# A change to a kernel

A Trainium2 kernel in raw Bass. Each change is traced through the code before it is run; then its result is given, and at the end why.

## The inputs

From the reference program:

~~~python
kernel_name = 'mk_adaln_d1_jaxref_r4_29a58e'
~~~

The reference program's inputs, by name, type and shape:

~~~text
L0_attn_x: float32 [16, 512, 256]
L0_attn_Wq: float32 [256, 256]
L0_attn_bq: float32 [256]
L0_attn_Wk: float32 [256, 256]
L0_attn_bk: float32 [256]
L0_attn_Wv: float32 [256, 256]
L0_attn_bv: float32 [256]
L0_attn_Wo: float32 [256, 256]
L0_attn_bo: float32 [256]
L0_ffn_signatures_raw: float32 [64, 256]
L0_ffn_knot_values: float32 [8]
L0_ffn_temperature: float32 [1]
L0_ffn_compress_w1: float32 [256, 64]
L0_ffn_compress_b1: float32 [64]
L0_ffn_compress_w2: float32 [64, 2]
L0_ffn_compress_b2: float32 [2]
L0_ffn_spline_w1: float32 [64, 2, 16]
L0_ffn_spline_b1: float32 [64, 16]
L0_ffn_spline_w2: float32 [64, 16, 1]
L0_ffn_spline_b2: float32 [64, 1]
L0_ffn_directions: float32 [64, 256]
L0_ffn_norm_gamma: float32 [256]
L0_ffn_norm_beta: float32 [256]
L0_ffn_output_scale: float32 [1]
L0_c: float32 [16, 256]
L0_wmod: float32 [256, 1536]
~~~

## The kernel

This version passes the check below. Parts that the changes do not touch are left out, as marked.

~~~python
from contextlib import ExitStack
import concourse.bass as bass
from concourse import mybir
F32 = mybir.dt.float32
F32R = mybir.dt.float32r
BF16 = mybir.dt.bfloat16
ALU = mybir.AluOpType
ACT = mybir.ActivationFunctionType
X = mybir.AxisListType.X
P = 128
EPS = 1e-5
TEMP_EPS = 1e-6
# ... lines 13 to 19 left out
class Chain:
    def __init__(self, sem, per):
        self.sem, self.per, self.n, self.i = sem, per, 0, 0
    def at(self, i):
        self.i = i
    def mark(self, ins):
        self.n = self.n % self.per + 1
        ins.then_inc(self.sem, 1)
    def wait(self, eng):
        eng.wait_ge(self.sem, self.per * self.i + self.n)
    def link(self, eng, ins):
        self.mark(ins)
        self.wait(eng)
def need(eng, sem, count):
    if isinstance(count, int) and count <= 0:
        return
    eng.wait_ge(sem, count)
def adaln_kernel(nc, ins, out):
    x_in, wq_in, wo_in = ins["L0_attn_x"], ins["L0_attn_Wq"], ins["L0_attn_Wo"]
    B, S, D = x_in.shape
    NT = S // P
    KC = D // P
    PAIRS = B // 2
    LAG = 2
    PT = 2 * NT
    NTILES = ins["L0_ffn_signatures_raw"].shape[0]
    K = ins["L0_ffn_knot_values"].shape[0]
    H = ins["L0_ffn_compress_w1"].shape[1]
    GRID = ins["L0_ffn_spline_b1"].shape[1]
    TPC = 8
    NCL = NTILES // TPC
    NCOMP = ins["L0_ffn_compress_w2"].shape[1]
# ... lines 52 to 54 left out
    GW = PAR + D
# ... lines 56 to 58 left out
    with ExitStack() as ctx:
        def sb(name, shape, dt=F32):
            return ctx.enter_context(nc.sbuf_tensor(name, shape, dt))
        def sem(name):
            return ctx.enter_context(nc.semaphore(name))
        banks = [ctx.enter_context(nc.psum_tensor(f"bank{i}", [P, 512], F32)) for i in range(8)]
# ... lines 65 to 67 left out
        attn_ps = banks[7]
# ... lines 69 to 92 left out
        w2_rows = sb("w2_rows", [P, H, NCOMP])
        b2_row = sb("b2_row", [P, NCOMP])
        knots = sb("knots", [P, K])
        knot_step = sb("knot_step", [P, K - 1])
        inv_temp = sb("inv_temp", [P, 1])
        out_scale = sb("out_scale", [P, 1])
        steps = sb("steps", [P, K])
        falling = sb("falling", [P, TPC])
        x_sb = [sb(f"x{s}", [P, NT, D]) for s in range(2)]
        st1 = sb("st1", [P, NT, 6])
        sum1, dif1, var1, guess1, newt1, rstd1, nmr1 = (
            sb(n, [P, NT]) for n in ("sum1", "dif1", "var1", "guess1", "newt1", "rstd1", "nmr1"))
# ... lines 105 to 108 left out
        ga_row = [sb(f"ga_row{s}", [P, D]) for s in range(2)]
# ... lines 110 to 116 left out
        rowsum = [sb(f"rowsum{s}", [P, NT]) for s in range(2)]
        rinv = sb("rinv", [P, NT])
        gated = [sb(f"gated{j}", [P, D]) for j in range(2)]
        x2 = [sb(f"x2_{s}", [P, NT, D]) for s in range(2)]
        st2 = sb("st2", [P, PT, 6])
        gb_row = [sb(f"gb_row{s}", [P, 2, D]) for s in range(2)]
        sum2, dif2, var2, guess2, newt2, rstd2, nmr2 = (
            sb(n, [P, PT]) for n in ("sum2", "dif2", "var2", "guess2", "newt2", "rstd2", "nmr2"))
        wide = sb("wide", [P, 4 * KC * S])
        xhat2 = wide[:, 0:PT * D].rearrange("p (t d) -> p t d", t=PT)
# ... lines 127 to 131 left out
        hid = sb("hid", [P, PT, H])
        w2prod = sb("w2prod", [P, PT, NCOMP, H])
        comp = sb("comp", [P, PT, NCOMP])
        cmp_t = sb("cmp_t", [P, PT, NCOMP])
        E8 = PT * TPC
# ... lines 137 to 143 stand in the diff
        picked = sb("picked", [P, PT, NTILES])
        onehot = sb("onehot", [P, PT, P], BF16)
        onehotT = sb("onehotT", [P, PT * P], F32R)
        gath = sb("gath", [P, PT, GW])
        sp0 = sb("sp0", [P, PT, GRID])
        sp1 = sb("sp1", [P, PT, GRID])
        mag = sb("mag", [P, PT])
        y = sb("y", [P, PT, D])
        st3 = sb("st3", [P, PT, 6])
        sum3, dif3, var3, guess3, newt3, rstd3, nmr3 = (
            sb(n, [P, PT]) for n in ("sum3", "dif3", "var3", "guess3", "newt3", "rstd3", "nmr3"))
        res = sb("res", [P, PT, D])
# ... lines 156 to 163 left out
        ln1_var, ln1_guess, ln1_ready = sem("ln1_var"), sem("ln1_guess"), sem("ln1_ready")
        xhat_ready = sem("xhat_ready")
# ... lines 166 to 177 left out
        probs_rdy = sem("probs_ready")
# ... lines 179 to 181 left out
        st2_rdy = sem("x2_stats_ready")
        gated_rdy = sem("gated_ready")
        x2_rdy = sem("x2_ready")
        ln2_var = sem("ln2_var")
        ln2_guess, ln2_ready = sem("ln2_guess"), sem("ln2_ready")
        xhat2_rdy = sem("xhat2_ready")
        h2t_done = sem("xhat2_turned")
# ... lines 189 to 191 left out
        fs_rdy = sem("ffn_scores_ready")
        bt_done = sem("h2_turned_back")
# ... lines 194 to 199 stand in the diff
        oht_done = sem("onehot_turned")
        oht_rdy = sem("onehotT_ready")
        ga_done = sem("gather_done")
# ... lines 203 to 208 stand in the diff
        act_guess2 = Chain(sem("act_chain_ln2"), 1)
        act_guess3 = Chain(sem("act_chain_ln3"), 1)
# ... lines 211 to 221 stand in the diff
        bq, bk, bv = (sb(n, [P, KC]) for n in ("bq", "bk", "bv"))
        bo2 = sb("bo2", [2, D])
# ... lines 224 to 229 left out
        sraw = sb("sraw", [NTILES, D])
        sraw8 = h2_tok[0:NCL, :, :]
        sq = sb("sq", [NTILES, D])
        sq8 = y[0:NCL, :, :]
# ... lines 234 to 240 left out
        def seq(p, s):
            return 2 * p + s
# ... lines 243 to 255 left out
        def _(sp):
            def col(a):
                return a.rearrange("(c p) -> p c", p=P)
            def row(a, n):
# ... lines 260 to 557 left out
        def _(act):
            A = nc.scalar.activation
# ... lines 560 to 563 left out
            G = GRID
# ... lines 565 to 577 left out
            def ln_guess(out_, var, ready, chain, i, signal):
                act.wait_ge(ready, i + 1)
                chain.link(act, A(out_, var, ACT.Ln))
                A(out_, out_, ACT.Exp, scale=-0.5).then_inc(signal, 1)
# ... lines 582 to 587 left out
            def a_xhat(p, s, t):
                b = seq(p, s)
                act.wait_ge(ln1_ready, b + 1)
                need(act, xt_done, KC * b)
                A(xhat[:, t, :], x_sb[s][:, t, :], ACT.Identity, bias=nmr1[:, t:t + 1],
                  scale=rstd1[:, t:t + 1]).then_inc(xhat_ready, 1)
            @step
            def a_evict(p, s, c):
# ... lines 596 to 598 left out
                A(h_full[:, c, :], turn_ps[TURN[f"XT{s}{c}"]][:, :], ACT.Identity,
                  bias=sa_col[:, c, bass.ds(b, 1)], scale=ca_col[:, c, bass.ds(b, 1)]).then_inc(h_ready, 1)
            @step
            def b_g(p, s, c):
                b = seq(p, s)
                act.wait_ge(g_done, KC * b + c + 1)
                need(act, scores_done, NT * b)
                A(g_hi[:, c, :], mix_ps[MIX[f"G{s}{c}"]][:, :], ACT.Identity,
                  bias=g_bias[:, c:c + 1]).then_inc(g_hi_rdy, 1)
            @step
            def b_v(p, s, t):
                b = seq(p, s)
                act.wait_ge(vproj_done, NT * b + t + 1)
                need(act, pv_done, NT * (b - 1))
                A(v_sb[s][:, t, :], mix_ps[MIX[f"V{s}{t}"]][:, 0:VW], ACT.Identity).then_inc(v_ready, 1)
            @step
            def b_abs(p, s, t):
# ... lines 616 to 621 stand in the diff
            def b_exp(p, s, t):
                b, w = seq(p, s), (t + 1) * P
                act.wait_ge(rowmax, NT * b + t + 1)
                need(act, pt_done, NT * b + t - 1)
                if t == 0:
                    need(act, gated_rdy, NT * (b - 1))
                A(probs[t % 2][:, 0:w], absc[t % 2][:, 0:w], ACT.Exp, bias=negmax[:, t:t + 1],
                  accum_out=rowsum[s][:, t:t + 1]).then_inc(probs_rdy, 1)
            @step
            def b_pt(p, s, t):
                b, w = seq(p, s), (t + 1) * P
                act.wait_ge(pt_done, NT * b + t + 1)
                need(act, pv_done, NT * b + t - 1)
                A(probsT[t % 2][:, 0:w], turn_ps[TURN[f"PT{s}{t}"]][:, 0:w], ACT.Identity).then_inc(pt_rdy, 1)
            @step
# ... lines 637 to 648 stand in the diff
                b = seq(p, s)
                act.wait_ge(h2t_done, 2 * KC * p + u + 1)
                need(act, h2_lo_rdy, 2 * KC * (p - 1) + u + 1)
                need(act, bt_done, NT * (p - 1) + 2 * (s + 1))
                A(h2_full[:, s, m, :], turn_ps[TURN[f"H2T{u}"]][:, :], ACT.Identity,
                  bias=sb_col[:, m, bass.ds(b, 1)], scale=cb_col[:, m, bass.ds(b, 1)]).then_inc(h2_rdy, 1)
            @step
            def c_fs(p, u):
                n_ = min(3, PT - 3 * u)
                act.wait_ge(fs_done, 3 * p + u + 1)
                need(act, onehot_rdy, p)
                need(act, pregelu, p)
                A(fs[:, 3 * u:3 * u + n_, :].rearrange("p t f -> p (t f)"), mix_ps[MIX[f"FS{u}"]][:, 0:n_ * FW],
                  ACT.Identity).then_inc(fs_rdy, 1)
            @step
            def c_back(p, u):
                act.wait_ge(bt_done, NT * p + u + 1)
                need(act, y_sem, PT * (p - 1) + 2 * (u + 1))
                A(h2_tok[:, 2 * u:2 * u + 2, :].rearrange("p t d -> p (t d)"), mix_ps[MIX[f"BT{u}"]][:, :],
                  ACT.Identity).then_inc(h2_tok_rdy, 1)
            @step
            def c_exp_cl(p):
                act.wait_ge(zc_rdy, p + 1)
                A(z_cl[:, :], z_cl[:, :], ACT.Exp, scale=-1.0).then_inc(ec_rdy, 1)
            @step
            def c_exp_lo(p):
                act.wait_ge(zl_rdy, p + 1)
                A(z_lo[:, :], z_lo[:, :], ACT.Exp, scale=-1.0).then_inc(el_rdy, 1)
            @step
            def c_gelu(p):
                act.wait_ge(pregelu, p + 1)
                A(hid[:, :, :], hid[:, :, :], ACT.Gelu).then_inc(gelu_rdy, 1)
            @step
            def c_tanh(p):
                act.wait_ge(pretanh, p + 1)
                need(act, y_sem, PT * (p - 1) + 1)
                A(comp[:, :, :], cmp_t[:, :, :], ACT.Tanh).then_inc(tanh_rdy, 1)
                nc.scalar.preload_act_table_set("natural_log_exp_and_others")
            @step
            def c_onehot(p, u):
                act.wait_ge(oht_done, 2 * p + u + 1)
                need(act, ga_done, PT * (p - 1) + NT * (u + 1))
                A(onehotT[:, u * S:(u + 1) * S], turn_ps[TURN[f"OHT{u}"]][:, :].bitcast(BF16)[:, 0:S],
                  ACT.Identity).then_inc(oht_rdy, 1)
            @step
            def c_gath(p, t):
                act.wait_ge(ga_done, PT * p + t + 1)
                need(act, y_sem, PT * (p - 1) + t + 1)
                A(gath[:, t, :], mix_ps[MIX[f"GA{t}"]][:, 0:GW], ACT.Identity).then_inc(gath_rdy, 1)
# ... lines 698 to 702 left out
            def c_yhat(p, t):
                act.wait_ge(ln3_ready, p + 1)
                A(y[:, t, :], y[:, t, :], ACT.Identity, bias=nmr3[:, t:t + 1],
                  scale=rstd3[:, t:t + 1]).then_inc(yhat_rdy, 1)
            act.wait_ge(s_dve, DVE_SETUP)
            def superstep(k):
# ... lines 709 to 712 left out
                b_v(k - 1, 0, 2)
# ... lines 714 to 723 stand in the diff
                c_h2(k - 2, 0)
# ... lines 725 to 728 left out
                a_xhat(k - 1, 1, 1)
# ... lines 730 to 739 stand in the diff
                b_pt(k - 1, 0, 1)
# ... lines 741 to 803 left out
        def _(pool):
            gp = nc.gpsimd
            n = [0]
            def link(ins_):
                n[0] += 1
                ins_.then_inc(s_pool, 1)
                pool.wait_ge(s_pool, n[0])
# ... lines 811 to 824 left out
            def split_h(p, s, c):
                pool.wait_ge(h_hi_rdy, KC * seq(p, s) + c + 1)
                gp.tensor_tensor(h_lo[s][:, c, :], h_full[:, c, :], h_hi[s][:, c, :].bitcast(F32),
                                 ALU.subtract).then_inc(h_lo_rdy, 1)
            @step
            def mask(p, s, t):
                pool.wait_ge(absc_ready, NT * seq(p, s) + t + 1)
                d = absc[t % 2][:, t * P:(t + 1) * P]
                gp.tensor_tensor(d, d, causal[:, :], ALU.add).then_inc(masked, 1)
            @step
            def residual(p, s, t):
# ... lines 836 to 841 stand in the diff
                s, m = u // KC, u % KC
                pool.wait_ge(h2_hi_rdy, 2 * KC * p + u + 1)
# ... lines 844 to 862 stand in the diff
                base(k - 2, 0)
# ... lines 864 to 874 left out
                residual(k - 1, 0, 0)
# ... lines 876 to 889 stand in the diff
                finish(k - 2, 1)
            pipeline(pool, superstep)
        @block.vector
        def _(dve):
            v = nc.vector
            tt, ts, stt, red = v.tensor_tensor, v.tensor_scalar, v.scalar_tensor_tensor, v.tensor_reduce
            n = [0]
            def mark(ins_):
                n[0] += 1
                ins_.then_inc(s_dve, 1)
            def link(ins_):
                mark(ins_)
                dve.wait_ge(s_dve, n[0])
# ... lines 903 to 960 left out
            for i, (dst, add) in enumerate(((sa_col, 0.0), (ca_col, 1.0), (sb_col, 0.0), (cb_col, 1.0))):
                mark(ts(flat(dst), banks[6][:, i * KC * B:(i + 1) * KC * B], add, None, ALU.add))
            link(v.tensor_copy(f_full[:, :, 0:NCL + NTILES],
                               banks[7][:, 0:KC * FW].rearrange("p (c f) -> p c f", c=KC)[:, :, 0:NCL + NTILES]))
            link(v.tensor_copy(flat(f_hi), flat(f_full)))
            mark(tt(flat(f_lo), flat(f_full), flat(f_hi).bitcast(F32), ALU.subtract))
            lo = slice(NTILES, P)
            link(v.tensor_copy(table[:, :], t_full[:, :]))
            link(tt(t_full[lo, :], t_full[lo, :], table[lo, :].bitcast(F32), ALU.subtract))
            link(v.tensor_copy(table[lo, :], t_full[lo, :]))
            mark(tt(knot_step[:, :], knots[:, 1:K], knots[:, 0:K - 1], ALU.subtract))
# ... lines 972 to 989 stand in the diff
                if t == 0:
# ... lines 991 to 1006 stand in the diff
                need(dve, scores_done, NT * (b - 1))
# ... lines 1008 to 1010 left out
            def b_split(p, s, c):
                dve.wait_ge(g_hi_rdy, KC * seq(p, s) + c + 1)
                stt(out=g_lo[:, c, :], in0=mix_ps[MIX[f"G{s}{c}"]][:, :], scalar=g_bias[:, c:c + 1],
                    in1=g_hi[:, c, :].bitcast(F32), op0=ALU.add, op1=ALU.subtract).then_inc(g_lo_rdy, 1)
            @step
            def b_max(p, s, t):
# ... lines 1017 to 1049 stand in the diff
                dve.wait_ge(h2_rdy, 2 * KC * p + u + 1)
                need(dve, fs_done, 3 * p)
                v.tensor_copy(h2_hi[:, s, m, :], h2_full[:, s, m, :]).then_inc(h2_hi_rdy, 1)
            @step
            def c_z(p):
                dve.wait_ge(fs_rdy, 3 * (p + 1))
                ts_z(z_cl[:, :].rearrange("p (t j) -> p t j", t=PT), fs[:, :, 0:NCL]).then_inc(zc_rdy, 1)
# ... lines 1057 to 1164 stand in the diff
                    op0=ALU.mult, op1=ALU.add).then_inc(y_sem, 1)
            @step
            def c_stats(p, t):
                dve_ln3.at(p)
# ... lines 1169 to 1215 stand in the diff
                b_stats(k - 1, 0, 1)
                b_stats(k - 1, 0, 2)
                b_stats(k - 1, 0, 3)
                b_max(k - 1, 1, 0)
                b_max(k - 1, 1, 1)
                a_stats(k, 0, 0)
# ... lines 1222 to 1247 stand in the diff
                c_y(k - 2, 3)
                c_y(k - 2, 4)
# ... lines 1250 to 1255 left out
                c_stats(k - 2, 3)
                c_stats(k - 2, 4)
# ... lines 1258 to 1265 stand in the diff
        'L0_ffn_compress_b1', 'L0_ffn_compress_w2', 'L0_ffn_compress_b2', 'L0_ffn_spline_w1', 'L0_ffn_spline_b1',
        'L0_ffn_spline_w2', 'L0_ffn_spline_b2', 'L0_ffn_directions', 'L0_ffn_norm_gamma', 'L0_ffn_norm_beta',
# ... lines 1268 to 1283 left out
~~~

## The check

Each version is built for the chip and then run in the instruction-level simulator with its race detector on. The run must end, and the outputs must be finite and agree with the reference within bounds. A version can fail by a data race, a semaphore race, a deadlock, NaN or inf, wrong values, a read of memory that it has not written, or a refusal by the build. The simulator fills memory that was never written with NaN and refuses most reads of bytes that still belong to an earlier tile.

## Change 1, to the kernel above

~~~diff
--- before.py
+++ after.py
@@ -137,7 +137,7 @@
         z_cl = sb("z_cl", [P, E8])
         z_lo = sb("z_lo", [P, E8])
         cal = [sb(f"cal{j}", [P, E8]) for j in range(5)]
-        cal7 = [sb(f"cal7_{j}", [P, E8, K - 1]) for j in range(2)]
+        cal7 = [sb(f"cal7_{j}", [P, E8, K - 1]) for j in range(3)]
         best = sb("best", [P, PT])
         oh_cl = sb("oh_cl", [P, PT, NCL])
         oh_lo = sb("oh_lo", [P, PT, TPC])
@@ -194,6 +194,8 @@
         h2_tok_rdy = sem("h2_tok_ready")
         zc_rdy, ec_rdy = sem("cluster_z_ready"), sem("cluster_exp_ready")
         zl_rdy, el_rdy = sem("local_z_ready"), sem("local_exp_ready")
+        knot_sel, knot_prod = sem("knot_selected"), sem("knot_products")
+        w2_prod = sem("w2_products")
         pregelu, gelu_rdy = sem("pregelu_ready"), sem("gelu_ready")
         pretanh, tanh_rdy = sem("pretanh_ready"), sem("tanh_ready")
         onehot_rdy = sem("onehot_ready")
@@ -203,6 +205,7 @@
         gath_rdy = sem("gathered_ready")
         ln3_var, ln3_guess, ln3_ready = sem("ln3_var"), sem("ln3_guess"), sem("ln3_ready")
         yhat_rdy = sem("yhat_ready")
+        base_rdy = sem("base_ready")
         res_rdy = sem("result_ready")
         y_sem = sem("y_ready")
         act_guess1 = Chain(sem("act_chain_a"), 1)
@@ -211,11 +214,11 @@
         dve_a = Chain(sem("dve_chain_a"), NT + 5 + 3)
         dve_b = Chain(sem("dve_chain_b"), NT)
         dve_ln2 = Chain(sem("dve_chain_ln2"), 5 + 3)
-        dve_route = Chain(sem("dve_chain_route"), 2 * (13 + 5) + 3 + PT)
-        dve_comp = Chain(sem("dve_chain_comp"), NCOMP + 1)
+        dve_route = Chain(sem("dve_chain_route"), 2 * 16 + 3 + 2)
+        dve_comp = Chain(sem("dve_chain_comp"), 1)
         dve_spline = Chain(sem("dve_chain_spline"), 8)
         dve_ln3 = Chain(sem("dve_chain_ln3"), PT + 5 + 3)
-        pool_c = Chain(sem("pool_chain_c"), 4)
+        pool_c = Chain(sem("pool_chain_c"), 2)
         wq, wk, wv, wo = (res[:, KC * i:KC * (i + 1), :] for i in range(4))
         woT = sb("woT", [P, KC, D])
         wmod_sb = wide[:, 0:KC * 6 * D].rearrange("p (c n) -> p c n", c=KC)
@@ -616,6 +619,7 @@
                 b, w = seq(p, s), (t + 1) * P
                 act.wait_ge(scores_done, NT * b + t + 1)
                 act.wait_ge(v_ready, NT * b + t + 1)
+                need(act, probs_rdy, NT * b + t - 1)
                 A(absc[t % 2][:, 0:w], score_ps[t % 2][:, 0:w], ACT.Abs, bias=v_sb[s][:, t, D:D + 1],
                   scale=SCALE).then_inc(absc_ready, 1)
             @step
@@ -637,12 +641,6 @@
             def c_guess2(p):
                 act_guess2.at(p)
                 ln_guess(guess2[:, :], var2[:, :], ln2_var, act_guess2, p, ln2_guess)
-            @step
-            def c_xhat2(p, t):
-                act.wait_ge(ln2_ready, p + 1)
-                need(act, h2t_done, 2 * KC * (p - 1) + KC * (t // NT + 1))
-                A(xhat2[:, t, :], x2[t // NT][:, t % NT, :], ACT.Identity, bias=nmr2[:, t:t + 1],
-                  scale=rstd2[:, t:t + 1]).then_inc(xhat2_rdy, 1)
             @step
             def c_h2(p, u):
                 s, m = u // KC, u % KC
@@ -714,10 +712,6 @@
                 b_v(k - 1, 0, 3)
                 c_guess2(k - 2)
                 b_abs(k - 1, 0, 0)
-                c_xhat2(k - 2, 0)
-                c_xhat2(k - 2, 1)
-                c_xhat2(k - 2, 2)
-                c_xhat2(k - 2, 3)
                 b_abs(k - 1, 0, 1)
                 b_exp(k - 1, 0, 0)
                 a_guess(k - 1, 1)
@@ -730,10 +724,6 @@
                 a_xhat(k - 1, 1, 2)
                 a_xhat(k - 1, 1, 3)
                 b_pt(k - 1, 0, 0)
-                c_xhat2(k - 2, 4)
-                c_xhat2(k - 2, 5)
-                c_xhat2(k - 2, 6)
-                c_xhat2(k - 2, 7)
                 a_evict(k - 1, 1, 0)
                 a_evict(k - 1, 1, 1)
                 b_exp(k - 1, 0, 2)
@@ -836,6 +826,7 @@
                 pool.wait_ge(gated_rdy, NT * seq(p, s) + t + 1)
                 if t == 0:
                     need(pool, xhat2_rdy, PT * (p - 1) + NT * (s + 1))
+                    need(pool, base_rdy, 2 * (p - 1) + s + 1)
                 gp.tensor_tensor(x2[s][:, t, :], gated[t % 2][:, :], x_sb[s][:, t, :], ALU.add).then_inc(x2_rdy, 1)
             @step
             def split_h2(p, u):
@@ -844,19 +835,30 @@
                 gp.tensor_tensor(h2_lo[:, s, m, :], h2_full[:, s, m, :], h2_hi[:, s, m, :].bitcast(F32),
                                  ALU.subtract).then_inc(h2_lo_rdy, 1)
             @step
+            def knot_product(p, local, i):
+                pool.wait_ge(knot_sel, 2 * p + local + 1)
+                row = (knots[:, 0:K - 1], knot_step[:, :])[i].unsqueeze(1).broadcast_to([P, E8, K - 1])
+                gp.tensor_tensor(cal7[1 + i][:, :, :], cal7[0][:, :, :], row, ALU.mult).then_inc(knot_prod, 1)
+            @step
+            def w2_product(p, o):
+                pool.wait_ge(gelu_rdy, p + 1)
+                need(pool, pretanh, p)
+                gp.tensor_tensor(w2prod[:, :, o, :], hid[:, :, :], w2_rows[:, :, o].unsqueeze(1).broadcast_to([P, PT, H]),
+                                 ALU.mult).then_inc(w2_prod, 1)
+            @step
             def base(p, s):
-                pool_c.at(p)
                 pool.wait_ge(gb_ld[s], 16 * (p + 1))
                 pool.wait_ge(x2_rdy, NT * seq(p, s) + NT)
                 need(pool, sent[s], 16 * p)
-                pool_c.mark(gp.tensor_tensor(res[:, NT * s:NT * (s + 1), :], x2[s][:, :, :],
-                                             gb_row[s][:, 1:2, :].broadcast_to([P, NT, D]), ALU.add))
+                gp.tensor_tensor(res[:, NT * s:NT * (s + 1), :], x2[s][:, :, :],
+                                 gb_row[s][:, 1:2, :].broadcast_to([P, NT, D]), ALU.add).then_inc(base_rdy, 1)
             @step
             def finish(p, s):
                 pool_c.at(p)
                 pool.wait_ge(yhat_rdy, PT * p + NT * (s + 1))
                 ys = y[:, NT * s:NT * (s + 1), :]
                 pool_c.link(pool, gp.tensor_tensor(ys, ys, gb_row[s][:, 0:1, :].broadcast_to([P, NT, D]), ALU.mult))
+                pool.wait_ge(base_rdy, 2 * p + s + 1)
                 rs = res[:, NT * s:NT * (s + 1), :]
                 gp.tensor_tensor(rs, rs, ys, ALU.add).then_inc(res_rdy, 1)
             def superstep(k):
@@ -876,14 +878,20 @@
                 residual(k - 1, 0, 1)
                 residual(k - 1, 0, 2)
                 residual(k - 1, 0, 3)
+                knot_product(k - 2, local=False, i=0)
+                knot_product(k - 2, local=False, i=1)
                 mask(k - 1, 1, 0)
                 mask(k - 1, 1, 1)
                 mask(k - 1, 1, 2)
                 mask(k - 1, 1, 3)
                 residual(k - 1, 1, 0)
+                knot_product(k - 2, local=True, i=0)
+                knot_product(k - 2, local=True, i=1)
                 split_h(k, 0, 0)
                 split_h(k, 0, 1)
                 residual(k - 1, 1, 1)
+                w2_product(k - 2, 0)
+                w2_product(k - 2, 1)
                 residual(k - 1, 1, 2)
                 residual(k - 1, 1, 3)
                 finish(k - 2, 0)
@@ -972,18 +980,31 @@
             link(ts(inv_temp[:, :], inv_temp[:, :], TEMP_EPS, None, ALU.add))
             link(v.reciprocal(inv_temp[:, :], inv_temp[:, :]))
             assert n[0] == DVE_SETUP, n
-            def variance(chain, st, sums, dif, var, signal):
-                chain.mark(tt(sums, st[:, :, 1], st[:, :, 4], ALU.add))
-                chain.mark(tt(var, st[:, :, 2], st[:, :, 5], ALU.add))
-                chain.link(dve, tt(dif, st[:, :, 1], st[:, :, 4], ALU.subtract))
-                chain.mark(tt(dif, dif, dif, ALU.mult))
-                chain.link(dve, ts(var, var, 1.0 / D, EPS, ALU.mult, ALU.add))
-                stt(out=var, in0=dif, scalar=0.25, in1=var, op0=ALU.mult, op1=ALU.add).then_inc(signal, 1)
-            def newton(chain, var, guess, tmp, rstd, nmr, sums, signal):
-                chain.link(dve, tt(tmp, guess, guess, ALU.mult))
-                chain.link(dve, stt(out=tmp, in0=tmp, scalar=-0.5, in1=var, op0=ALU.mult, op1=ALU.mult))
-                chain.link(dve, stt(out=rstd, in0=tmp, scalar=1.5, in1=guess, op0=ALU.add, op1=ALU.mult))
-                stt(out=nmr, in0=sums, scalar=-0.5, in1=rstd, op0=ALU.mult, op1=ALU.mult).then_inc(signal, 1)
+            VAR_STEPS, NORM_STEPS = 4, 4
+            def variance(i, chain, st, sums, dif, var, signal):
+                if i in (1, 3):
+                    chain.wait(dve)
+                if i == 0:
+                    chain.mark(tt(dif, st[:, :, 1], st[:, :, 4], ALU.subtract))
+                    chain.mark(tt(var, st[:, :, 2], st[:, :, 5], ALU.add))
+                elif i == 1:
+                    chain.mark(tt(dif, dif, dif, ALU.mult))
+                    chain.mark(ts(var, var, 1.0 / D, EPS, ALU.mult, ALU.add))
+                elif i == 2:
+                    chain.mark(tt(sums, st[:, :, 1], st[:, :, 4], ALU.add))
+                else:
+                    stt(out=var, in0=dif, scalar=0.25, in1=var, op0=ALU.mult, op1=ALU.add).then_inc(signal, 1)
+            def newton(i, chain, var, guess, tmp, rstd, nmr, sums, signal):
+                if i == 0:
+                    chain.mark(tt(tmp, guess, guess, ALU.mult))
+                    return
+                chain.wait(dve)
+                if i == 1:
+                    chain.mark(stt(out=tmp, in0=tmp, scalar=-0.5, in1=var, op0=ALU.mult, op1=ALU.mult))
+                elif i == 2:
+                    chain.mark(stt(out=rstd, in0=tmp, scalar=1.5, in1=guess, op0=ALU.add, op1=ALU.mult))
+                else:
+                    stt(out=nmr, in0=sums, scalar=-0.5, in1=rstd, op0=ALU.mult, op1=ALU.mult).then_inc(signal, 1)
             @step
             def a_stats(p, s, t):
                 dve_a.at(seq(p, s))
@@ -991,16 +1012,18 @@
                     dve.wait_ge(x_ld[s], 16 * (p + 1))
                 dve_a.mark(v.bn_stats(st1[:, t, :], x_sb[s][:, t, :]))
             @step
-            def a_var(p, s):
+            def a_var(p, s, i):
                 dve_a.at(seq(p, s))
-                dve_a.wait(dve)
-                variance(dve_a, st1, sum1[:, :], dif1[:, :], var1[:, :], ln1_var)
-            @step
-            def a_norm(p, s):
+                if i == 0:
+                    dve_a.wait(dve)
+                variance(i, dve_a, st1, sum1[:, :], dif1[:, :], var1[:, :], ln1_var)
+            @step
+            def a_norm(p, s, i):
                 dve_a.at(seq(p, s))
-                dve.wait_ge(ln1_guess, seq(p, s) + 1)
-                need(dve, xhat_ready, NT * seq(p, s))
-                newton(dve_a, var1[:, :], guess1[:, :], newt1[:, :], rstd1[:, :], nmr1[:, :], sum1[:, :], ln1_ready)
+                if i == 0:
+                    dve.wait_ge(ln1_guess, seq(p, s) + 1)
+                    need(dve, xhat_ready, NT * seq(p, s))
+                newton(i, dve_a, var1[:, :], guess1[:, :], newt1[:, :], rstd1[:, :], nmr1[:, :], sum1[:, :], ln1_ready)
             @step
             def a_split(p, s, c):
                 b = seq(p, s)
@@ -1017,33 +1040,44 @@
                 dve.wait_ge(masked, NT * seq(p, s) + t + 1)
                 red(negmax[:, t:t + 1], absc[t % 2][:, 0:(t + 1) * P], X, ALU.max, negate=True).then_inc(rowmax, 1)
             @step
+            def b_rinv(p, s, t):
+                b = seq(p, s)
+                dve_b.at(b)
+                dve.wait_ge(probs_rdy, NT * b + t + 1)
+                dve_b.mark(v.reciprocal(rinv[:, t:t + 1], rowsum[s][:, t:t + 1]))
+            @step
             def b_gate(p, s, t):
                 b = seq(p, s)
-                dve_b.at(b)
                 if t == 0:
                     dve.wait_ge(ga_ld[s], 16 * (p + 1))
-                dve.wait_ge(probs_rdy, NT * b + t + 1)
-                dve_b.mark(v.reciprocal(rinv[:, t:t + 1], rowsum[s][:, t:t + 1]))
                 dve.wait_ge(pv_done, NT * b + t + 1)
                 need(dve, x2_rdy, NT * b + t - 1)
-                dve_b.wait(dve)
-                stt(out=gated[t % 2][:, :], in0=attn_ps[:, 0:D], scalar=rinv[:, t:t + 1],
-                    in1=ga_row[s][:, :], op0=ALU.mult, op1=ALU.mult).then_inc(gated_rdy, 1)
+                dve.wait_ge(dve_b.sem, NT * b + t + 1)
+                stt(out=gated[t % 2][:, :], in0=attn_ps[:, 0:D], scalar=rinv[:, t:t + 1], in1=ga_row[s][:, :],
+                    op0=ALU.mult, op1=ALU.mult).then_inc(gated_rdy, 1)
             @step
             def b_stats(p, s, t):
                 dve.wait_ge(x2_rdy, NT * seq(p, s) + t + 1)
                 v.bn_stats(st2[:, NT * s + t, :], x2[s][:, t, :]).then_inc(st2_rdy, 1)
             @step
-            def c_var(p):
+            def c_var(p, i):
                 dve_ln2.at(p)
-                dve.wait_ge(st2_rdy, PT * (p + 1))
-                variance(dve_ln2, st2, sum2[:, :], dif2[:, :], var2[:, :], ln2_var)
-            @step
-            def c_norm(p):
+                if i == 0:
+                    dve.wait_ge(st2_rdy, PT * (p + 1))
+                variance(i, dve_ln2, st2, sum2[:, :], dif2[:, :], var2[:, :], ln2_var)
+            @step
+            def c_norm(p, i):
                 dve_ln2.at(p)
-                dve.wait_ge(ln2_guess, p + 1)
-                need(dve, xhat2_rdy, PT * p)
-                newton(dve_ln2, var2[:, :], guess2[:, :], newt2[:, :], rstd2[:, :], nmr2[:, :], sum2[:, :], ln2_ready)
+                if i == 0:
+                    dve.wait_ge(ln2_guess, p + 1)
+                    need(dve, xhat2_rdy, PT * p)
+                newton(i, dve_ln2, var2[:, :], guess2[:, :], newt2[:, :], rstd2[:, :], nmr2[:, :], sum2[:, :], ln2_ready)
+            @step
+            def c_xhat2(p, t):
+                dve.wait_ge(ln2_ready, p + 1)
+                need(dve, h2t_done, 2 * KC * (p - 1) + KC * (t // NT + 1))
+                ts(xhat2[:, t, :], x2[t // NT][:, t % NT, :], rstd2[:, t:t + 1], nmr2[:, t:t + 1],
+                   ALU.mult, ALU.add).then_inc(xhat2_rdy, 1)
             @step
             def c_split(p, u):
                 s, m = u // KC, u % KC
@@ -1057,108 +1091,134 @@
             @step
             def c_hidden(p):
                 dve.wait_ge(fs_rdy, 3 * (p + 1))
+                need(dve, w2_prod, NCOMP * p)
                 tt(hid[:, :, :], fs[:, :, NCL + NTILES:FW], b1_row[:, :].unsqueeze(1).broadcast_to([P, PT, H]),
                    ALU.add).then_inc(pregelu, 1)
             def ts_z(dst, src):
                 return ts(dst, src, inv_temp[:, 0:1], Z_MIN, ALU.mult, ALU.max)
-            def link_c(ins_):
-                dve_route.link(dve, ins_)
             K1 = K - 1
+            ROUND = float(2 ** 23)
             row7 = lambda a: a.unsqueeze(1).broadcast_to([P, E8, K1])
             col7 = lambda a: a.unsqueeze(2).broadcast_to([P, E8, K1])
             ix, fl, vl, vd, gates = (a[:, :] for a in cal)
-            def knot_below(e):
-                link_c(ts(e, e, 1.0, None, ALU.add))
-                link_c(v.reciprocal(ix, e))
-                link_c(ts(ix, ix, float(K1), None, ALU.mult))
-                m6 = cal7[0][:, :, 0:K1 - 1]
-                link_c(tt(m6, ix.unsqueeze(2).broadcast_to([P, E8, K1 - 1]),
-                          steps[:, 1:K1].unsqueeze(1).broadcast_to([P, E8, K1 - 1]), ALU.is_ge))
-                link_c(red(fl, m6, X, ALU.add))
-            def knot_values():
-                link_c(tt(cal7[0][:, :, :], col7(fl), row7(steps[:, 0:K1]), ALU.is_equal))
-                link_c(tt(cal7[1][:, :, :], cal7[0][:, :, :], row7(knots[:, 0:K1]), ALU.mult))
-                link_c(red(vl, cal7[1][:, :, :], X, ALU.add))
-                link_c(tt(cal7[1][:, :, :], cal7[0][:, :, :], row7(knot_step[:, :]), ALU.mult))
-                link_c(red(vd, cal7[1][:, :, :], X, ALU.add))
-            def first_best(onehot_):
-                link_c(tt(ix, ix, fl, ALU.subtract))
-                link_c(tt(ix, ix, vd, ALU.mult))
-                link_c(tt(gates, vl, ix, ALU.add))
+            @step
+            def c_calibrate(p, local, i):
+                e = z_lo[:, :] if local else z_cl[:, :]
+                dve_route.at(p)
+                if i == 0:
+                    dve.wait_ge(el_rdy if local else ec_rdy, p + 1)
+                    dve_route.mark(ts(e, e, 1.0, None, ALU.add))
+                    return
+                if i in (7, 8):
+                    dve.wait_ge(knot_prod, 4 * p + 2 * local + i - 6)
+                    dve_route.mark(red((vl, vd)[i - 7], cal7[i - 6][:, :, :], X, ALU.add))
+                    return
+                dve_route.wait(dve)
+                if i == 1:
+                    dve_route.mark(v.reciprocal(ix, e))
+                elif i == 2:
+                    dve_route.mark(ts(ix, ix, float(K1), None, ALU.mult))
+                elif i == 3:
+                    dve_route.mark(ts(vl, ix, K1 - 0.6, ROUND, ALU.min, ALU.add))
+                elif i == 4:
+                    dve_route.mark(stt(out=vd, in0=vl, scalar=-ROUND, in1=ix, op0=ALU.add, op1=ALU.is_gt))
+                elif i == 5:
+                    dve_route.mark(stt(out=fl, in0=vl, scalar=-ROUND, in1=vd, op0=ALU.add, op1=ALU.subtract))
+                elif i == 6:
+                    dve_route.mark(tt(ix, ix, fl, ALU.subtract))
+                    tt(cal7[0][:, :, :], col7(fl), row7(steps[:, 0:K1]), ALU.is_equal).then_inc(knot_sel, 1)
+                elif i == 9:
+                    dve_route.mark(tt(ix, ix, vd, ALU.mult))
+                else:
+                    dve_route.mark(tt(gates, vl, ix, ALU.add))
+            @step
+            def c_best(p, local, i):
+                onehot_ = oh_lo[:, :, :] if local else oh_cl[:, :, :]
+                dve_route.at(p)
+                dve_route.wait(dve)
                 gate = gates.rearrange("p (t j) -> p t j", t=PT)
                 rank = cal[0][:, :].rearrange("p (t j) -> p t j", t=PT)
                 spread = best[:, :].unsqueeze(2).broadcast_to([P, PT, TPC])
-                link_c(red(best[:, :], gate, X, ALU.max))
-                link_c(tt(rank, gate, spread, ALU.is_equal))
-                link_c(tt(rank, rank, falling[:, :].unsqueeze(1).broadcast_to([P, PT, TPC]), ALU.mult))
-                link_c(red(best[:, :], rank, X, ALU.max))
-                link_c(tt(onehot_, rank, spread, ALU.is_equal))
-            @step
-            def c_below(p, local):
+                if i == 0:
+                    dve_route.mark(red(best[:, :], gate, X, ALU.max))
+                elif i == 1:
+                    dve_route.mark(tt(rank, gate, spread, ALU.is_equal))
+                elif i == 2:
+                    dve_route.mark(tt(rank, rank, falling[:, :].unsqueeze(1).broadcast_to([P, PT, TPC]), ALU.mult))
+                elif i == 3:
+                    dve_route.mark(red(best[:, :], rank, X, ALU.max))
+                else:
+                    dve_route.mark(tt(onehot_, rank, spread, ALU.is_equal))
+            @step
+            def c_pick(p, i):
                 dve_route.at(p)
-                dve.wait_ge(el_rdy if local else ec_rdy, p + 1)
-                knot_below(z_lo[:, :] if local else z_cl[:, :])
-            @step
-            def c_knots(p, local):
-                dve_route.at(p)
-                knot_values()
-            @step
-            def c_best(p, local):
-                dve_route.at(p)
-                first_best(oh_lo[:, :, :] if local else oh_cl[:, :, :])
-            @step
-            def c_pick(p):
-                dve_route.at(p)
+                if i != 1:
+                    dve_route.wait(dve)
                 pick = picked[:, :, :].rearrange("p t (c j) -> p t c j", c=NCL)
-                for q in range(2):
-                    tiles = slice(NT * q, NT * (q + 1))
+                zl = z_lo[:, :].rearrange("p (t j) -> p t j", t=PT)
+                if i < 2:
+                    tiles = slice(NT * i, NT * (i + 1))
                     dve_route.mark(tt(pick[:, tiles], fs[:, tiles, NCL:NCL + NTILES].rearrange("p t (c j) -> p t c j", c=NCL),
                                       oh_cl[:, tiles, :].unsqueeze(3).broadcast_to([P, NT, NCL, TPC]), ALU.mult))
-                dve_route.wait(dve)
-                zl = z_lo[:, :].rearrange("p (t j) -> p t j", t=PT)
-                link_c(red(zl, pick.rearrange("p t c j -> p t j c"), X, ALU.add))
-                ts_z(zl, zl).then_inc(zl_rdy, 1)
-            @step
-            def c_onehot(p):
+                elif i == 2:
+                    dve_route.mark(red(zl, pick.rearrange("p t c j -> p t j c"), X, ALU.add))
+                else:
+                    ts_z(zl, zl).then_inc(zl_rdy, 1)
+            @step
+            def c_onehot(p, i):
                 dve_route.at(p)
-                need(dve, oht_done, 2 * p)
-                for q in range(PT):
-                    dve_route.mark(tt(onehot[:, q, 0:NTILES].rearrange("p (c j) -> p c j", c=NCL),
-                                      oh_cl[:, q, :].unsqueeze(2).broadcast_to([P, NCL, TPC]),
-                                      oh_lo[:, q, :].unsqueeze(1).broadcast_to([P, NCL, TPC]), ALU.mult))
-                dve_route.wait(dve)
-                v.tensor_copy(onehot[:, :, NTILES:P], onehot[:, :, 0:NTILES]).then_inc(onehot_rdy, 1)
-            @step
-            def c_comp(p):
+                if i != 1:
+                    dve_route.wait(dve)
+                if i < 2:
+                    if i == 0:
+                        need(dve, oht_done, 2 * p)
+                    q = slice(NT * i, NT * (i + 1))
+                    dve_route.mark(tt(onehot[:, q, 0:NTILES].rearrange("p t (c j) -> p t c j", c=NCL),
+                                      oh_cl[:, q, :].unsqueeze(3).broadcast_to([P, NT, NCL, TPC]),
+                                      oh_lo[:, q, :].unsqueeze(2).broadcast_to([P, NT, NCL, TPC]), ALU.mult))
+                else:
+                    v.tensor_copy(onehot[:, :, NTILES:P], onehot[:, :, 0:NTILES]).then_inc(onehot_rdy, 1)
+            @step
+            def c_comp(p, i):
                 dve_comp.at(p)
-                dve.wait_ge(gelu_rdy, p + 1)
-                for o in range(NCOMP):
-                    dve_comp.mark(tt(w2prod[:, :, o, :], hid[:, :, :],
-                                     w2_rows[:, :, o].unsqueeze(1).broadcast_to([P, PT, H]), ALU.mult))
-                dve_comp.wait(dve)
-                need(dve, tanh_rdy, p)
-                dve_comp.link(dve, red(cmp_t[:, :, :], w2prod[:, :, :, :], X, ALU.add))
-                tt(cmp_t[:, :, :], cmp_t[:, :, :], b2_row[:, :].unsqueeze(1).broadcast_to([P, PT, NCOMP]),
-                   ALU.add).then_inc(pretanh, 1)
-            @step
-            def c_spline(p):
+                if i == 0:
+                    dve.wait_ge(w2_prod, NCOMP * (p + 1))
+                    need(dve, tanh_rdy, p)
+                    dve_comp.mark(red(cmp_t[:, :, :], w2prod[:, :, :, :], X, ALU.add))
+                else:
+                    dve_comp.wait(dve)
+                    tt(cmp_t[:, :, :], cmp_t[:, :, :], b2_row[:, :].unsqueeze(1).broadcast_to([P, PT, NCOMP]),
+                       ALU.add).then_inc(pretanh, 1)
+            @step
+            def c_spline(p, i):
                 G = GRID
                 dve_spline.at(p)
-                dve.wait_ge(tanh_rdy, p + 1)
-                dve.wait_ge(gath_rdy, PT * (p + 1))
-                cb = lambda i: comp[:, :, i:i + 1].broadcast_to([P, PT, G])
-                link_s = lambda ins_: dve_spline.link(dve, ins_)
-                dve_spline.mark(tt(sp0[:, :, :], gath[:, :, 0:G], cb(0), ALU.mult))
-                link_s(tt(sp1[:, :, :], gath[:, :, G:2 * G], cb(1), ALU.mult))
-                link_s(tt(sp0[:, :, :], sp0[:, :, :], sp1[:, :, :], ALU.add))
-                link_s(tt(sp0[:, :, :], sp0[:, :, :], gath[:, :, 2 * G:3 * G], ALU.add))
-                link_s(stt(out=sp0[:, :, :], in0=sp0[:, :, :], scalar=0.0, in1=gath[:, :, 3 * G:4 * G],
-                           op0=ALU.max, op1=ALU.mult))
-                link_s(red(mag[:, :], sp0[:, :, :], X, ALU.add))
-                link_s(tt(mag[:, :], mag[:, :], gath[:, :, 4 * G], ALU.add))
-                link_s(ts(mag[:, :], mag[:, :], out_scale[:, 0:1], None, ALU.mult))
+                cb = lambda j: comp[:, :, j:j + 1].broadcast_to([P, PT, G])
+                mark_s = dve_spline.mark
+                if i == 0:
+                    dve.wait_ge(tanh_rdy, p + 1)
+                    dve.wait_ge(gath_rdy, PT * (p + 1))
+                    mark_s(tt(sp0[:, :, :], gath[:, :, 0:G], cb(0), ALU.mult))
+                    mark_s(tt(sp1[:, :, :], gath[:, :, G:2 * G], cb(1), ALU.mult))
+                    return
+                dve_spline.wait(dve)
+                if i == 1:
+                    mark_s(tt(sp0[:, :, :], sp0[:, :, :], sp1[:, :, :], ALU.add))
+                elif i == 2:
+                    mark_s(tt(sp0[:, :, :], sp0[:, :, :], gath[:, :, 2 * G:3 * G], ALU.add))
+                elif i == 3:
+                    mark_s(stt(out=sp0[:, :, :], in0=sp0[:, :, :], scalar=0.0, in1=gath[:, :, 3 * G:4 * G],
+                               op0=ALU.max, op1=ALU.mult))
+                elif i == 4:
+                    mark_s(red(mag[:, :], sp0[:, :, :], X, ALU.add))
+                elif i == 5:
+                    mark_s(tt(mag[:, :], mag[:, :], gath[:, :, 4 * G], ALU.add))
+                else:
+                    mark_s(ts(mag[:, :], mag[:, :], out_scale[:, 0:1], None, ALU.mult))
             @step
             def c_y(p, t):
+                dve_spline.at(p)
+                dve_spline.wait(dve)
                 dve.wait_ge(h2_tok_rdy, NT * p + t // 2 + 1)
                 need(dve, res_rdy, 2 * (p - 1) + t // NT + 1)
                 stt(out=y[:, t, :], in0=gath[:, t, PAR:GW], scalar=mag[:, t:t + 1], in1=h2_tok[:, t, :],
@@ -1169,47 +1229,89 @@
                 dve.wait_ge(y_sem, PT * p + t + 1)
                 dve_ln3.mark(v.bn_stats(st3[:, t, :], y[:, t, :]))
             @step
-            def c_var3(p):
+            def c_var3(p, i):
                 dve_ln3.at(p)
-                dve_ln3.wait(dve)
-                variance(dve_ln3, st3, sum3[:, :], dif3[:, :], var3[:, :], ln3_var)
-            @step
-            def c_norm3(p):
+                if i == 0:
+                    dve_ln3.wait(dve)
+                variance(i, dve_ln3, st3, sum3[:, :], dif3[:, :], var3[:, :], ln3_var)
+            @step
+            def c_norm3(p, i):
                 dve_ln3.at(p)
-                dve.wait_ge(ln3_guess, p + 1)
-                need(dve, yhat_rdy, PT * p)
-                newton(dve_ln3, var3[:, :], guess3[:, :], newt3[:, :], rstd3[:, :], nmr3[:, :], sum3[:, :], ln3_ready)
+                if i == 0:
+                    dve.wait_ge(ln3_guess, p + 1)
+                    need(dve, yhat_rdy, PT * p)
+                newton(i, dve_ln3, var3[:, :], guess3[:, :], newt3[:, :], rstd3[:, :], nmr3[:, :], sum3[:, :], ln3_ready)
             def superstep(k):
-                c_var(k - 2)
+                c_var(k - 2, 0)
+                c_var(k - 2, 1)
+                c_var(k - 2, 2)
+                c_var(k - 2, 3)
                 b_split(k - 1, 0, 0)
                 b_split(k - 1, 0, 1)
-                c_norm(k - 2)
+                c_norm(k - 2, 0)
+                c_norm(k - 2, 1)
+                c_norm(k - 2, 2)
+                c_norm(k - 2, 3)
+                c_xhat2(k - 2, 0)
+                c_xhat2(k - 2, 1)
+                c_xhat2(k - 2, 2)
+                c_xhat2(k - 2, 3)
+                c_xhat2(k - 2, 4)
+                c_xhat2(k - 2, 5)
+                c_xhat2(k - 2, 6)
+                c_xhat2(k - 2, 7)
                 a_stats(k - 1, 1, 0)
                 a_stats(k - 1, 1, 1)
                 a_stats(k - 1, 1, 2)
                 a_stats(k - 1, 1, 3)
-                a_var(k - 1, 1)
+                a_var(k - 1, 1, 0)
+                a_var(k - 1, 1, 1)
+                a_var(k - 1, 1, 2)
+                a_var(k - 1, 1, 3)
                 b_max(k - 1, 0, 0)
                 b_max(k - 1, 0, 1)
-                a_norm(k - 1, 1)
+                a_norm(k - 1, 1, 0)
+                a_norm(k - 1, 1, 1)
+                a_norm(k - 1, 1, 2)
+                a_norm(k - 1, 1, 3)
                 c_split(k - 2, 0)
                 c_split(k - 2, 1)
                 b_max(k - 1, 0, 2)
                 a_split(k - 1, 1, 0)
                 a_split(k - 1, 1, 1)
+                b_rinv(k - 1, 0, 0)
                 b_gate(k - 1, 0, 0)
                 b_max(k - 1, 0, 3)
                 c_split(k - 2, 2)
                 c_split(k - 2, 3)
+                b_rinv(k - 1, 0, 1)
                 b_gate(k - 1, 0, 1)
+                b_rinv(k - 1, 0, 2)
                 b_gate(k - 1, 0, 2)
                 c_z(k - 2)
                 c_hidden(k - 2)
+                b_rinv(k - 1, 0, 3)
                 b_gate(k - 1, 0, 3)
-                c_below(k - 2, local=False)
-                c_knots(k - 2, local=False)
-                c_best(k - 2, local=False)
-                c_pick(k - 2)
+                c_calibrate(k - 2, local=False, i=0)
+                c_calibrate(k - 2, local=False, i=1)
+                c_calibrate(k - 2, local=False, i=2)
+                c_calibrate(k - 2, local=False, i=3)
+                c_calibrate(k - 2, local=False, i=4)
+                c_calibrate(k - 2, local=False, i=5)
+                c_calibrate(k - 2, local=False, i=6)
+                c_calibrate(k - 2, local=False, i=7)
+                c_calibrate(k - 2, local=False, i=8)
+                c_calibrate(k - 2, local=False, i=9)
+                c_calibrate(k - 2, local=False, i=10)
+                c_best(k - 2, local=False, i=0)
+                c_best(k - 2, local=False, i=1)
+                c_best(k - 2, local=False, i=2)
+                c_best(k - 2, local=False, i=3)
+                c_best(k - 2, local=False, i=4)
+                c_pick(k - 2, 0)
+                c_pick(k - 2, 1)
+                c_pick(k - 2, 2)
+                c_pick(k - 2, 3)
                 b_split(k - 1, 1, 0)
                 b_split(k - 1, 1, 1)
                 b_stats(k - 1, 0, 0)
@@ -1222,26 +1324,58 @@
                 a_stats(k, 0, 1)
                 a_stats(k, 0, 2)
                 a_stats(k, 0, 3)
-                a_var(k, 0)
+                a_var(k, 0, 0)
+                a_var(k, 0, 1)
+                a_var(k, 0, 2)
+                a_var(k, 0, 3)
                 b_max(k - 1, 1, 2)
                 b_max(k - 1, 1, 3)
-                a_norm(k, 0)
+                a_norm(k, 0, 0)
+                a_norm(k, 0, 1)
+                a_norm(k, 0, 2)
+                a_norm(k, 0, 3)
+                b_rinv(k - 1, 1, 0)
                 b_gate(k - 1, 1, 0)
-                c_below(k - 2, local=True)
-                c_knots(k - 2, local=True)
-                c_best(k - 2, local=True)
-                c_onehot(k - 2)
+                c_calibrate(k - 2, local=True, i=0)
+                c_calibrate(k - 2, local=True, i=1)
+                c_calibrate(k - 2, local=True, i=2)
+                c_calibrate(k - 2, local=True, i=3)
+                c_calibrate(k - 2, local=True, i=4)
+                c_calibrate(k - 2, local=True, i=5)
+                c_calibrate(k - 2, local=True, i=6)
+                c_calibrate(k - 2, local=True, i=7)
+                c_calibrate(k - 2, local=True, i=8)
+                c_calibrate(k - 2, local=True, i=9)
+                c_calibrate(k - 2, local=True, i=10)
+                c_best(k - 2, local=True, i=0)
+                c_best(k - 2, local=True, i=1)
+                c_best(k - 2, local=True, i=2)
+                c_best(k - 2, local=True, i=3)
+                c_best(k - 2, local=True, i=4)
+                c_onehot(k - 2, 0)
+                c_onehot(k - 2, 1)
+                c_onehot(k - 2, 2)
                 a_split(k, 0, 0)
                 a_split(k, 0, 1)
+                b_rinv(k - 1, 1, 1)
                 b_gate(k - 1, 1, 1)
-                c_comp(k - 2)
+                c_comp(k - 2, 0)
+                c_comp(k - 2, 1)
+                b_rinv(k - 1, 1, 2)
                 b_gate(k - 1, 1, 2)
+                b_rinv(k - 1, 1, 3)
                 b_gate(k - 1, 1, 3)
                 b_stats(k - 1, 1, 0)
                 b_stats(k - 1, 1, 1)
                 b_stats(k - 1, 1, 2)
                 b_stats(k - 1, 1, 3)
-                c_spline(k - 2)
+                c_spline(k - 2, 0)
+                c_spline(k - 2, 1)
+                c_spline(k - 2, 2)
+                c_spline(k - 2, 3)
+                c_spline(k - 2, 4)
+                c_spline(k - 2, 5)
+                c_spline(k - 2, 6)
                 c_y(k - 2, 0)
                 c_y(k - 2, 1)
                 c_y(k - 2, 2)
@@ -1258,8 +1392,14 @@
                 c_stats(k - 2, 5)
                 c_stats(k - 2, 6)
                 c_stats(k - 2, 7)
-                c_var3(k - 2)
-                c_norm3(k - 2)
+                c_var3(k - 2, 0)
+                c_var3(k - 2, 1)
+                c_var3(k - 2, 2)
+                c_var3(k - 2, 3)
+                c_norm3(k - 2, 0)
+                c_norm3(k - 2, 1)
+                c_norm3(k - 2, 2)
+                c_norm3(k - 2, 3)
             pipeline(dve, superstep)
 _INS = ['L0_attn_x', 'L0_attn_Wq', 'L0_attn_bq', 'L0_attn_Wk', 'L0_attn_bk', 'L0_attn_Wv', 'L0_attn_bv', 'L0_attn_Wo',
         'L0_attn_bo', 'L0_ffn_signatures_raw', 'L0_ffn_knot_values', 'L0_ffn_temperature', 'L0_ffn_compress_w1',
~~~

### Trace

1. Hunks in order.
 - `cal7` goes from 2 to 3 buffers.
 - New semaphores: `knot_sel`, `knot_prod`, `w2_prod`, `base_rdy`.
 - Chain sizes change: `dve_route` 2*16+3+2, `dve_comp` 1, `pool_c` 2.
 - `b_abs` gains a wait on `probs_rdy`.
 - `c_xhat2` leaves ACT (definition and eight calls) and becomes a DVE `ts` into `xhat2`.
 - Pool gains `knot_product` (writes `cal7[1]`, `cal7[2]`) and `w2_product` (writes `w2prod`). `base` signals `base_rdy`; `residual` and `finish` wait on it.
 - On DVE, `variance`, `newton`, calibrate, best, pick, onehot, comp and spline are cut into single steps. `b_rinv` splits from `b_gate`. The floor is computed by adding 2^23.
 - The DVE and Pool supersteps list the new steps.

2. Shapes: names and calls give NT=4, KC=2, PT=8, TPC=8, E8=64. `cal7` grows by 64*(K-1)*4 bytes per partition, which is small; the total cannot be formed from the printed lines.

3. Chain totals.
 - `variance` marks 2+2+1=5 and `newton` 3. `dve_a` is 4+8=12, `dve_ln2` 8, `dve_ln3` 8+8=16; all match.
 - `dve_route`: calibrate marks once at each of i=0..10 (the second instruction at i=6 signals `knot_sel`), so 11. `c_best` marks 5, giving 16. Twice that is 32, plus `c_pick` 3, plus `c_onehot` 2, which is 37 = 2*16+3+2.
 - `dve_comp` marks once. `dve_spline` marks 2+6=8. `pool_c` links once per s: 2.
 - At p=0, p=1 and the last pair `n` returns to `per`, so `per*i+n` stays true.

4. `variance` order. i=0 writes `dif` and `var`; i=1 waits and squares or scales in place; i=2 writes `sums` from `st`; i=3 waits for all five. Could the next `bn_stats` overwrite `st` before `sums` reads it? The i=3 wait covers the `sums` mark. `newton` waits before each of i=1, 2, 3, and i=0 follows `ln*_guess`. Each dependent read is held by a semaphore, as the Trainium skill requires for a read after a write on VectorE.

5. `c_xhat2` on DVE. Two `[P,1]` pointer scalars are both F32; the Trainium skill asks only that they share a dtype. `rstd2` was waited on before the `nmr2` instruction, and `nmr2` signals `ln2_ready`, which is waited for. `x2` is complete, since `ln2_ready` follows `st2_rdy` for all eight tiles. Overwriting `xhat2` needs `h2t_done` of 4(p-1)+2 or 4p, that is, only the previous pair. The setup alias `wmod_sb` in `wide` was consumed before DVE read bank 6 for the modulation columns. All eight ACT calls are gone, so only DVE raises `xhat2_rdy`.

6. `b_rinv` and `b_gate`. `dve.wait_ge(dve_b.sem, NT * b + t + 1)`: at b=0, t=0 it is 1; at b=3, t=2 it is 15. Each `b_rinv` precedes its gate in the list and raises exactly one mark. ACT overwrites `rowsum` after `gated_rdy` NT*(b-1), which follows the rinv reads.

7. `b_abs` wait. For t=2 it needs NT*b+1, so exp 0 of the same sequence. For t=1 it needs all four exps of the previous one. Can ACT issue that abs before the exp it waits for? `absc[t % 2]` holds the operand of that exp, so the old order must already place the exp first, or the values would have been lost. No cycle.

8. Calibration values. i=3 gives `vl` = min(ix, K1-0.6)+2^23, rounded to an integer since spacing at 2^23 is 1. i=4 tests whether the rounded value exceeds `ix`; i=5 subtracts that bit. With K1=7: 2.5 gives 2, test 0, result 2. 3.5 gives 4, test 1, result 3. 7.0 clamps to 6.4, gives 6. The old count over `steps[1:K1]` also ends at K1-1. The floor agrees.

9. `cal7` ownership.
 - i=6 writes `cal7[0]` and raises `knot_sel`; Pool waits for 2p+local+1.
 - Reductions wait for `4 * p + 2 * local + i - 6`: at p=0, 1, 2 for the cluster pass and 3, 4 for the local one. Index i-6 reads `cal7[1]` into `vl` and `cal7[2]` into `vd`, matching `knots` and `knot_step`.
 - Can Pool overwrite a product still being reduced? The reductions are marked and waited for at i=9, before the next i=6. Can DVE overwrite `cal7[0]` under Pool? Both products were awaited at i=7 and i=8.
 - `vl` and `vd` are overwritten at i=7 and 8 with no chain wait there, but i=6 waited for i=5, their last reader.
 - `knot_step` comes from DVE setup, and `knots` from a load that DVE setup waits for, both ahead of `knot_sel`. All operands are SBUF, legal for Pool.

10. `w2_product`. `hid` is awaited by `gelu_rdy`; the next `c_hidden` needs `w2_prod` NCOMP*p. `w2prod` is reused after `pretanh` p, raised by an instruction that waited for the reduction. The two calls, o=0 and 1, fit the two `cb` columns.

11. `base_rdy`. base(p,s) raises it to 2p+s+1; `finish` waits for exactly that. `residual` needs 2(p-1)+s+1. The place of base(k-2, 1) lies in lines left out; it must precede residual(k-1, 1, 0), since otherwise the old kernel would have read overwritten `x2[1]`.

12. `c_onehot` operands. `oh_lo[:, q, :].unsqueeze(2)` broadcast has free steps 8, 0, 1: three free dims that cannot merge. The Trainium skill gives tensor_tensor three 3-D patterns and carries the partition count separately, so three free dims fit. Halves write disjoint tiles; i=2 waits for both. `oht_done` is needed at i=0, before either write.

13. Deadlock between Pool and DVE.
 - Cluster: DVE stops at i=7 until Pool has passed residual(k-1, 0, 0..3). Their gates, and `a_split` and `c_split`, precede calibration on DVE. Closes.
 - Local: Pool must first pass mask(k-1, 1, 0..3) and residual(k-1, 1, 0). mask 3 needs abs 3, which needs exp 1, which needs b_max(1, 1). All `b_max` of s=1 and gate(1, 0) precede local calibration.
 - `c_comp` 0 waits for Pool past `split_h(k, 0, *)` and residual(1, 1); `a_split(k, 0, *)` and gate(1, 1) precede it. residual(1, 2) needs gate(1, 2), after `c_comp`, and Pool has by then done `w2_product`.
 - ACT reaches `c_gelu` under the same condition as before, when DVE itself blocked there.

14. `c_spline`: i=0 makes `sp0` and `sp1`; each later step waits. `cb` uses its own index j, so the step number does not leak. `c_y` waits 8p+8, covering the last `mag`.

15. Weighing: no fault is certain or plausible on the printed lines. The riskiest new access is Pool reading and writing `cal7` while DVE reuses it, closed by `knot_sel` one way and `dve.wait_ge(knot_prod, ...)` plus the i=9 chain wait the other. Residual doubt lies in left-out orderings and the SBUF total. The forecast is that it passes.

Verdict before the run: it passes the check (chance of passing: 86 in 100).

### Result

The version passed the check.

## Why change 1 passed

A near version deadlocked:

~~~text
DeadlockException: Deadlock detected!
simulate(): machine quiescent with 8 timeline(s) still parked — deadlock:
  Core 0: DVE waits for an instruction of its own.
  The program has branches, so an instruction said to be still to come may never run.
  Core 0: DVE is stuck at I-4291 (TensorTensor, kernel.py:988): dve_chain_ln2 (Sem179) is 8 and must be >= 16. DVE I-4291 (TensorTensor, kernel.py:988) would add 1, but DVE is stuck at it; 23 more instructions would add to it.
[cut]
~~~

From that version to this one:

~~~diff
--- before.py
+++ after.py
@@ -983,5 +983,5 @@
             VAR_STEPS, NORM_STEPS = 4, 4
             def variance(i, chain, st, sums, dif, var, signal):
-                if i != 2:
+                if i in (1, 3):
                     chain.wait(dve)
                 if i == 0:
@@ -1015,4 +1015,6 @@
             def a_var(p, s, i):
                 dve_a.at(seq(p, s))
+                if i == 0:
+                    dve_a.wait(dve)
                 variance(i, dve_a, st1, sum1[:, :], dif1[:, :], var1[:, :], ln1_var)
             @step
@@ -1230,4 +1232,6 @@
             def c_var3(p, i):
                 dve_ln3.at(p)
+                if i == 0:
+                    dve_ln3.wait(dve)
                 variance(i, dve_ln3, st3, sum3[:, :], dif3[:, :], var3[:, :], ln3_var)
             @step
~~~

The most breakable place is the first DVE step of a new pair on a `Chain`. `wait` asks for `self.per * self.i + self.n`, and `n` falls back to 1 only at the next `mark`. After a full pair `n` equals `per`, so a wait issued before the new pair's first mark asks for marks that have not been issued yet. This rule comes from the code of `Chain`.

`dve_ln2` has 8 marks per pair, all from `variance` (5) and `newton` (3); `b_stats` signals `st2_rdy` instead. With `if i != 2:` the wait also ran at `i == 0`. For p=0, `n` is 0 and it passes. For p=1 it asks for 8*1+8=16 while only 8 marks exist, and the ninth is the `tt` behind the wait. The message says the same: `dve_chain_ln2` "is 8 and must be >= 16", with DVE waiting "for an instruction of its own".

The passing version uses `if i in (1, 3):`, so `c_var` at `i == 0` waits only on `st2_rdy`. `a_var` and `c_var3` keep their own chain wait at `i == 0`. There, 4 or 8 `bn_stats` marks of the same pair come first, so `n` is 4 or 8 and the targets 12b+4 and 16p+8 are reachable. `c_calibrate`, `c_comp` and `c_spline` likewise issue no chain wait at `i == 0`.

On a chip. No chip run of this version is shown, and a pass in the simulator leaves that open.

The trace in hindsight. The forecast was right. Steps 3 and 4 carried the deciding part: the mark totals and the waits at i=1 and i=3 of `variance`. Step 3 is false where it says "`n` returns to `per`, so `per*i+n` stays true": before a pair's first mark the target is a full period too high, 16 against 8 for `dve_ln2` at p=1. The trace therefore never asked why `c_var` must not wait at i=0. The other counts recompute: 37 for `dve_route`, 15 for the gate at b=3, t=2, and `knot_prod` targets 1 to 4. Step 11 on `base(k-2, 1)` and step 13 on `c_gelu` rested on left-out lines. The pass settles the open SBUF total and, for the simulator, those orderings.

To carry over. When a chained sequence is cut into separately scheduled steps, compute each chain wait at the second pair, before that pair's first mark: with this `Chain`, a stale `n` equal to `per` asks for marks still to come.
